# Rework of the state-space gate: where the SiLU of the normalised residual meets the scan output, and how the result is transposed into the residual

A Trainium2 kernel in Tile, reviewed for correctness before it was run.

## The reference

~~~python
import numpy as np
import jax
import jax.numpy as jnp
def _softmax(x, axis=-1):
    return jax.nn.softmax(x, axis=axis)
def _gelu(x):
    return jax.nn.gelu(x, approximate=True)
def _silu(x):
    return jax.nn.silu(x)
def _sigmoid(x):
    return jax.nn.sigmoid(x)
def _layernorm(x, axis=-1, eps=1e-05):
    m = jnp.mean(x, axis=axis, keepdims=True)
    v = jnp.var(x, axis=axis, keepdims=True)
    return (x - m) / jnp.sqrt(v + eps)
def _scatter_add(tgt, idx, src, axis=0):
    return tgt.at[idx].add(src)
def _segment_sum(src, seg, n):
    return jax.ops.segment_sum(src, seg, n)
kernel_name = 'mk_decoder_preln_d1_seqx_r4_34af18'
def setup_inputs(seed: int=0):
    np.random.seed(seed)
    _w = jnp.asarray
    def _rec_inputs():
        import jax
        import jax.numpy as jnp
        _rk = jax.random.key(seed)
        x = 2.818e-05 + 1 * jax.random.normal(jax.random.fold_in(_rk, 1), (4, 512, 512), jnp.float32)
        _lenS = 512 - jax.random.randint(jax.random.fold_in(_rk, 7), (4,), 0, max(1, 512 // 4) + 1, jnp.int32)
        _lenS2 = 512 - jax.random.randint(jax.random.fold_in(_rk, 8), (4,), 0, max(1, 512 // 4) + 1, jnp.int32)
        _ctx_1024P = jax.random.normal(jax.random.fold_in(_rk, 11), (4, 16, 256), jnp.float32)
        _ctx_1024c = jax.random.dirichlet(jax.random.fold_in(_rk, 511), 0.3 * jnp.ones((16,), jnp.float32), (4, 512))
        _ctx_1024t = jnp.einsum('bsk,bkd->bsd', _ctx_1024c, _ctx_1024P)
        _ctx_1024t = _ctx_1024t * jax.lax.rsqrt(jnp.mean(jnp.square(_ctx_1024t)) + 1e-12) * 0.953939
        ctx_1024 = 7.22013e-05 + 1.00017 * (_ctx_1024t + 0.3 * jax.random.normal(jax.random.fold_in(_rk, 611), (4, 512, 256), jnp.float32))
        return (x, ctx_1024)
    x, ctx_1024 = _rec_inputs()
    def _L0_attn_setup():
        import jax, jax.numpy as jnp
        import numpy as np
        D_MODEL = 512
        N_HEADS = 16
        N_KV_HEADS = 2
        D_HEAD = D_MODEL // N_HEADS
        N_GROUPS = N_HEADS // N_KV_HEADS
        B, T = (2, 512)
        key = jax.random.key(seed)
        ks = jax.random.split(key, 9)
        s = 0.02
        return {'x': jax.random.normal(ks[0], (B, T, D_MODEL), jnp.float32), 'Wq': jax.random.normal(ks[1], (D_MODEL, N_HEADS * D_HEAD), jnp.float32) * s, 'bq': jnp.zeros((N_HEADS * D_HEAD,), jnp.float32), 'Wk': jax.random.normal(ks[2], (D_MODEL, N_KV_HEADS * D_HEAD), jnp.float32) * s, 'bk': jnp.zeros((N_KV_HEADS * D_HEAD,), jnp.float32), 'Wv': jax.random.normal(ks[3], (D_MODEL, N_KV_HEADS * D_HEAD), jnp.float32) * s, 'bv': jnp.zeros((N_KV_HEADS * D_HEAD,), jnp.float32), 'Wo': jax.random.normal(ks[4], (D_MODEL, D_MODEL), jnp.float32) * s, 'bo': jnp.zeros((D_MODEL,), jnp.float32)}
    _L0_attn_all = _L0_attn_setup()
    _L0_attn_in = {k: v for k, v in _L0_attn_all.items() if k in ('Wq', 'bq', 'Wk', 'bk', 'Wv', 'bv', 'Wo', 'bo')}
    del _L0_attn_all
    def _L0_xattn_setup():
        import jax, jax.numpy as jnp
        import numpy as np
        B_, L_, D_MODEL = (4, 512, 256)
        D_STATE, D_CONV, EXPAND = (16, 4, 2)
        D_INNER = EXPAND * D_MODEL
        DT_RANK = (D_MODEL + 15) // 16
        def silu(x):
            return x * jax.nn.sigmoid(x)
        key = jax.random.key(seed)
        ks = jax.random.split(key, 10)
        f32 = jnp.float32
        hidden_states = jax.random.normal(ks[0], (B_, L_, D_MODEL), dtype=f32)
        z = jax.random.normal(ks[1], (B_, D_INNER, L_), dtype=f32)
        in_proj_w = jax.random.normal(ks[2], (D_INNER, D_MODEL), dtype=f32) * 0.02
        conv_w = jax.random.normal(ks[3], (D_INNER, 1, D_CONV), dtype=f32) * 0.1
        conv_b = jax.random.normal(ks[4], (D_INNER,), dtype=f32) * 0.02
        x_proj_w = jax.random.normal(ks[5], (DT_RANK + 2 * D_STATE, D_INNER), dtype=f32) * 0.02
        dt_proj_w = jax.random.uniform(ks[6], (D_INNER, DT_RANK), dtype=f32, minval=-DT_RANK ** (-0.5), maxval=DT_RANK ** (-0.5))
        dt = jnp.exp(jax.random.uniform(ks[7], (D_INNER,), dtype=f32, minval=np.log(0.001), maxval=np.log(0.1)))
        dt_proj_b = jnp.log(jnp.expm1(dt))
        A_log = jnp.log(jnp.broadcast_to(jnp.arange(1, D_STATE + 1, dtype=f32), (D_INNER, D_STATE)))
        D = jnp.ones((D_INNER,), f32)
        return {'hidden_states': hidden_states, 'z': z, 'in_proj_w': in_proj_w, 'conv_w': conv_w, 'conv_b': conv_b, 'x_proj_w': x_proj_w, 'dt_proj_w': dt_proj_w, 'dt_proj_b': dt_proj_b, 'A_log': A_log, 'D': D}
    _L0_xattn_all = _L0_xattn_setup()
    _L0_xattn_in = {k: v for k, v in _L0_xattn_all.items() if k in ('in_proj_w', 'conv_w', 'conv_b', 'x_proj_w', 'dt_proj_w', 'dt_proj_b', 'A_log', 'D')}
    del _L0_xattn_all
    def _L0_ffn_setup():
        import jax, jax.numpy as jnp
        import numpy as np
        HIDDEN = 512
        MOE_INTER = 256
        SHARED_INTER = 1024
        N_EXPERTS = 16
        TOP_K = 2
        N_GROUP = 4
        TOPK_GROUP = 2
        NORM_TOPK_PROB = True
        ROUTED_SCALING = 1.0
        def relu2(x):
            r = jax.nn.relu(x)
            return r * r
        def _get_topk_indices(scores, e_bias):
            T, E = scores.shape
            s = scores + e_bias[None, :]
            gsz = E // N_GROUP
            group_scores = jax.lax.top_k(s.reshape(T, N_GROUP, gsz), 2)[0].sum(-1)
            group_idx = jax.lax.top_k(group_scores, TOPK_GROUP)[1]
            group_mask = jnp.zeros((T, N_GROUP), dtype=bool).at[jnp.arange(T)[:, None], group_idx].set(True)
            score_mask = jnp.repeat(group_mask, gsz, axis=1)
            masked = jnp.where(score_mask, s, 0.0)
            topk_indices = jax.lax.top_k(masked, TOP_K)[1]
            return jax.lax.stop_gradient(topk_indices)
        def _router(x_flat, router_weight, e_bias):
            logits = jnp.einsum('th,eh->te', x_flat.astype(jnp.float32), router_weight.astype(jnp.float32))
            scores = jax.nn.sigmoid(logits)
            topk_indices = _get_topk_indices(scores, e_bias)
            topk_weights = jnp.take_along_axis(scores, topk_indices, axis=1)
            if NORM_TOPK_PROB:
                topk_weights = topk_weights / (topk_weights.sum(-1, keepdims=True) + 1e-20)
            return (topk_indices, topk_weights * ROUTED_SCALING)
        key = jax.random.key(seed)
        ks = jax.random.split(key, 6)
        s = 0.02
        hidden_states = jax.random.normal(ks[0], (1, 512, HIDDEN), dtype=jnp.float32)
        router_weight = jax.random.normal(ks[1], (N_EXPERTS, HIDDEN), dtype=jnp.float32) * s
        e_bias = jnp.zeros((N_EXPERTS,), dtype=jnp.float32)
        w_up = jax.random.normal(ks[2], (N_EXPERTS, HIDDEN, MOE_INTER), dtype=jnp.float32) * s
        w_down = jax.random.normal(ks[3], (N_EXPERTS, MOE_INTER, HIDDEN), dtype=jnp.float32) * s
        shared_up = jax.random.normal(ks[4], (HIDDEN, SHARED_INTER), dtype=jnp.float32) * s
        shared_down = jax.random.normal(ks[5], (SHARED_INTER, HIDDEN), dtype=jnp.float32) * s
        return {'hidden_states': hidden_states, 'router_weight': router_weight, 'e_bias': e_bias, 'w_up': w_up, 'w_down': w_down, 'shared_up': shared_up, 'shared_down': shared_down}
    _L0_ffn_all = _L0_ffn_setup()
    _L0_ffn_in = {k: v for k, v in _L0_ffn_all.items() if k in ('router_weight', 'e_bias', 'w_up', 'w_down', 'shared_up', 'shared_down')}
    del _L0_ffn_all
    return {'x': x, 'ctx_1024': ctx_1024, 'L0_attn_Wq': _L0_attn_in['Wq'], 'L0_attn_bq': _L0_attn_in['bq'], 'L0_attn_Wk': _L0_attn_in['Wk'], 'L0_attn_bk': _L0_attn_in['bk'], 'L0_attn_Wv': _L0_attn_in['Wv'], 'L0_attn_bv': _L0_attn_in['bv'], 'L0_attn_Wo': _L0_attn_in['Wo'], 'L0_attn_bo': _L0_attn_in['bo'], 'L0_xattn_in_proj_w': _L0_xattn_in['in_proj_w'], 'L0_xattn_conv_w': _L0_xattn_in['conv_w'], 'L0_xattn_conv_b': _L0_xattn_in['conv_b'], 'L0_xattn_x_proj_w': _L0_xattn_in['x_proj_w'], 'L0_xattn_dt_proj_w': _L0_xattn_in['dt_proj_w'], 'L0_xattn_dt_proj_b': _L0_xattn_in['dt_proj_b'], 'L0_xattn_A_log': _L0_xattn_in['A_log'], 'L0_xattn_D': _L0_xattn_in['D'], 'L0_ffn_router_weight': _L0_ffn_in['router_weight'], 'L0_ffn_e_bias': _L0_ffn_in['e_bias'], 'L0_ffn_w_up': _L0_ffn_in['w_up'], 'L0_ffn_w_down': _L0_ffn_in['w_down'], 'L0_ffn_shared_up': _L0_ffn_in['shared_up'], 'L0_ffn_shared_down': _L0_ffn_in['shared_down']}
def reference(x, ctx_1024, L0_attn_Wq, L0_attn_bq, L0_attn_Wk, L0_attn_bk, L0_attn_Wv, L0_attn_bv, L0_attn_Wo, L0_attn_bo, L0_xattn_in_proj_w, L0_xattn_conv_w, L0_xattn_conv_b, L0_xattn_x_proj_w, L0_xattn_dt_proj_w, L0_xattn_dt_proj_b, L0_xattn_A_log, L0_xattn_D, L0_ffn_router_weight, L0_ffn_e_bias, L0_ffn_w_up, L0_ffn_w_down, L0_ffn_shared_up, L0_ffn_shared_down):
    import jax
    import jax.numpy as jnp
    def _L0_attn_ref(x, Wq, bq, Wk, bk, Wv, bv, Wo, bo):
        import jax, jax.numpy as jnp
        import numpy as np
        D_MODEL = 512
        N_HEADS = 16
        N_KV_HEADS = 2
        D_HEAD = D_MODEL // N_HEADS
        N_GROUPS = N_HEADS // N_KV_HEADS
        B, T = (2, 512)
        Bx, Tx, C = x.shape
        Q = (x @ Wq + bq).reshape(Bx, Tx, N_HEADS, D_HEAD)
        K = (x @ Wk + bk).reshape(Bx, Tx, N_KV_HEADS, D_HEAD)
        V = (x @ Wv + bv).reshape(Bx, Tx, N_KV_HEADS, D_HEAD)
        Qg = Q.reshape(Bx, Tx, N_KV_HEADS, N_GROUPS, D_HEAD)
        scale = jnp.sqrt(jnp.float32(D_HEAD))
        scores = jnp.einsum('bqkgd,bskd->bkgqs', Qg, K) / scale
        causal = jnp.triu(jnp.ones((Tx, Tx), bool), k=1)
        scores = jnp.where(causal, -jnp.inf, scores)
        attn = jax.nn.softmax(scores, axis=-1)
        out = jnp.einsum('bkgqs,bskd->bqkgd', attn, V).reshape(Bx, Tx, C)
        return out @ Wo + bo
    def _L0_xattn_ref(hidden_states, z, in_proj_w, conv_w, conv_b, x_proj_w, dt_proj_w, dt_proj_b, A_log, D):
        import jax, jax.numpy as jnp
        import numpy as np
        B_, L_, D_MODEL = (4, 512, 256)
        D_STATE, D_CONV, EXPAND = (16, 4, 2)
        D_INNER = EXPAND * D_MODEL
        DT_RANK = (D_MODEL + 15) // 16
        def silu(x):
            return x * jax.nn.sigmoid(x)
        Bsz, L, _ = hidden_states.shape
        d_inner, _, d_conv = conv_w.shape
        dt_rank = dt_proj_w.shape[1]
        d_state = A_log.shape[1]
        x = jnp.einsum('bld,ed->bel', hidden_states, in_proj_w)
        xc = jax.lax.conv_general_dilated(x, conv_w, window_strides=(1,), padding=[(d_conv - 1, 0)], feature_group_count=d_inner, dimension_numbers=('NCH', 'OIH', 'NCH'))
        x = silu(xc + conv_b[None, :, None])
        x_dbl = jnp.einsum('bdl,ed->bel', x, x_proj_w)
        dt_low, Bm, Cm = jnp.split(x_dbl, [dt_rank, dt_rank + d_state], axis=1)
        dt = jnp.einsum('brl,dr->bdl', dt_low, dt_proj_w)
        dt = jax.nn.softplus(dt + dt_proj_b[None, :, None])
        A = -jnp.exp(A_log)
        dt_t = jnp.moveaxis(dt, -1, 0)
        B_t = jnp.moveaxis(Bm, -1, 0)
        C_t = jnp.moveaxis(Cm, -1, 0)
        u_t = jnp.moveaxis(x, -1, 0)
        def step(state, inp):
            d, b, c, u = inp
            dA = jnp.exp(d[..., None] * A)
            state = state * dA + (d * u)[..., None] * b[:, None, :]
            y = jnp.einsum('bdn,bn->bd', state, c)
            return (state, y)
        state0 = jnp.zeros((Bsz, d_inner, d_state), x.dtype)
        _, ys = jax.lax.scan(step, state0, (dt_t, B_t, C_t, u_t))
        y = jnp.moveaxis(ys, 0, 2)
        y = y + D[None, :, None] * x
        y = y * silu(z)
        return jnp.swapaxes(y, 1, 2)
    def _L0_ffn_ref(hidden_states, router_weight, e_bias, w_up, w_down, shared_up, shared_down):
        import jax, jax.numpy as jnp
        import numpy as np
        HIDDEN = 512
        MOE_INTER = 256
        SHARED_INTER = 1024
        N_EXPERTS = 16
        TOP_K = 2
        N_GROUP = 4
        TOPK_GROUP = 2
        NORM_TOPK_PROB = True
        ROUTED_SCALING = 1.0
        def relu2(x):
            r = jax.nn.relu(x)
            return r * r
        def _get_topk_indices(scores, e_bias):
            T, E = scores.shape
            s = scores + e_bias[None, :]
            gsz = E // N_GROUP
            group_scores = jax.lax.top_k(s.reshape(T, N_GROUP, gsz), 2)[0].sum(-1)
            group_idx = jax.lax.top_k(group_scores, TOPK_GROUP)[1]
            group_mask = jnp.zeros((T, N_GROUP), dtype=bool).at[jnp.arange(T)[:, None], group_idx].set(True)
            score_mask = jnp.repeat(group_mask, gsz, axis=1)
            masked = jnp.where(score_mask, s, 0.0)
            topk_indices = jax.lax.top_k(masked, TOP_K)[1]
            return jax.lax.stop_gradient(topk_indices)
        def _router(x_flat, router_weight, e_bias):
            logits = jnp.einsum('th,eh->te', x_flat.astype(jnp.float32), router_weight.astype(jnp.float32))
            scores = jax.nn.sigmoid(logits)
            topk_indices = _get_topk_indices(scores, e_bias)
            topk_weights = jnp.take_along_axis(scores, topk_indices, axis=1)
            if NORM_TOPK_PROB:
                topk_weights = topk_weights / (topk_weights.sum(-1, keepdims=True) + 1e-20)
            return (topk_indices, topk_weights * ROUTED_SCALING)
        orig_shape = hidden_states.shape
        x = hidden_states.reshape(-1, HIDDEN)
        T = x.shape[0]
        topk_indices, topk_weights = _router(x, router_weight, e_bias)
        combine = jnp.zeros((T, N_EXPERTS), dtype=topk_weights.dtype).at[jnp.arange(T)[:, None], topk_indices].add(topk_weights)
        h1 = jnp.einsum('th,ehi->tei', x, w_up)
        a = relu2(h1) * combine[:, :, None]
        routed = jnp.einsum('tei,eih->th', a, w_down)
        shared = relu2(hidden_states @ shared_up) @ shared_down
        return routed.reshape(orig_shape) + shared
    x = x + _L0_attn_ref(_layernorm(x, axis=-1), L0_attn_Wq, L0_attn_bq, L0_attn_Wk, L0_attn_bk, L0_attn_Wv, L0_attn_bv, L0_attn_Wo, L0_attn_bo)
    x = x + _L0_xattn_ref(ctx_1024, _layernorm(x, axis=-1), L0_xattn_in_proj_w, L0_xattn_conv_w, L0_xattn_conv_b, L0_xattn_x_proj_w, L0_xattn_dt_proj_w, L0_xattn_dt_proj_b, L0_xattn_A_log, L0_xattn_D)
    x = x + _L0_ffn_ref(_layernorm(x, axis=-1), L0_ffn_router_weight, L0_ffn_e_bias, L0_ffn_w_up, L0_ffn_w_down, L0_ffn_shared_up, L0_ffn_shared_down)
    return x
_drawn_inputs = setup_inputs
def setup_inputs(seed=0):
    import zlib
    import numpy as np
    out = dict(_drawn_inputs(seed))
    spreads = {'L0_attn_bq': (0.0, 0.8),
     'L0_attn_bk': (0.0, 2.0),
     'L0_attn_bv': (0.0, 0.1),
     'L0_attn_bo': (0.0, 0.1),
     'L0_xattn_D': (1.0, 0.6),
     'L0_ffn_e_bias': (0.0, 0.8)}
    factors = {'ctx_1024': 2.755,
     'L0_attn_Wq': 8.0,
     'L0_attn_Wk': 8.0,
     'L0_xattn_in_proj_w': 2.769,
     'L0_xattn_conv_w': 2.804,
     'L0_xattn_conv_b': 7.76,
     'L0_xattn_x_proj_w': 8.0,
     'L0_xattn_dt_proj_w': 8.0,
     'L0_xattn_dt_proj_b': 8.0,
     'L0_xattn_A_log': 8.0,
     'L0_ffn_router_weight': 8.0,
     'L0_ffn_w_up': 8.0,
     'L0_ffn_w_down': 8.0,
     'L0_ffn_shared_up': 8.0,
     'L0_ffn_shared_down': 8.0}
    for name, (base, spread) in spreads.items():
        noise = np.random.default_rng([zlib.crc32(name.encode()), seed]).standard_normal(out[name].shape)
        drawn = base * np.exp(spread * noise) if base else spread * noise
        out[name] = jnp.asarray(drawn.astype(out[name].dtype))
    for name, factor in factors.items():
        out[name] = (out[name] * factor).astype(out[name].dtype)
    return out
~~~

## The kernel before

This version gave wrong values:

~~~text
output 0 (4, 512, 512): relative error 1.267e+00 (under 2e-2 is asked for); farthest at (3, 85, 165): 12944.4404296875 for 1394.959228515625
~~~

~~~python
import math
from contextlib import ExitStack
import concourse.bass as bass
import concourse.tile as tile
from concourse import mybir
from concourse.bass import ts
from concourse.masks import make_causal_mask, make_identity
from concourse._compat import with_exitstack
F32 = mybir.dt.float32
AF = mybir.ActivationFunctionType
ALU = mybir.AluOpType
AX = mybir.AxisListType
PSUM = bass.MemoryType.PSUM
DRAM = bass.MemoryType.DRAM
P = 128
NEG = -1.0e30
LOWER = -3.0e38
@with_exitstack
def decoder_layer(
    ctx: ExitStack,
    tc: tile.TileContext,
    x: bass.AP,
    ctxT: bass.AP,
    wq: bass.AP,
    bq: bass.AP,
    wk: bass.AP,
    bk: bass.AP,
    wv: bass.AP,
    bv: bass.AP,
    wo: bass.AP,
    bo: bass.AP,
    in_projT: bass.AP,
    conv_w: bass.AP,
    conv_b: bass.AP,
    x_projT: bass.AP,
    dt_projT: bass.AP,
    dt_b: bass.AP,
    a_log: bass.AP,
    d_skip: bass.AP,
    routerT: bass.AP,
    e_bias: bass.AP,
    w_up: bass.AP,
    w_down: bass.AP,
    shared_up: bass.AP,
    shared_down: bass.AP,
    out: bass.AP,
):
    nc = tc.nc
    B, S, D = x.shape
    NT = S // P
    ND = D // P
    DH = 32
    NH = D // DH
    NKV = wk.shape[1] // DH
    HPT = P // DH
    GRP = NH // NKV
    DC = ctxT.shape[1]
    NDC = DC // P
    DI = in_projT.shape[1]
    NI = DI // P
    NS = a_log.shape[1]
    DR = dt_projT.shape[0]
    NX = x_projT.shape[1]
    TAPS = conv_w.shape[1]
    G = 4
    NE = w_up.shape[0]
    MI = w_up.shape[2]
    NM = MI // P
    NSH = shared_up.shape[1] // MI
    NG = 4
    EG = NE // NG
    EPS = 1e-5
    const = ctx.enter_context(tc.tile_pool(name="const", bufs=1))
    small = ctx.enter_context(tc.tile_pool(name="small", bufs=4))
    dram = ctx.enter_context(tc.tile_pool(name="dram", bufs=2, space=DRAM))
    ident = const.tile([P, P], F32, name="ident")
    make_identity(nc, ident)
    xres = const.tile([P, B, NT, D], F32, name="xres")
    def load_x(b):
        nc.sync.dma_start(xres[:, b], x[b].rearrange("(t p) d -> p t d", p=P))
    def layernorm(b, dst):
        mv = small.tile([P, NT, 2], F32, tag="mv", name=f"mv{b}")
        for t in range(NT):
            st = small.tile([P, 6], F32, tag="st", name=f"st{b}_{t}")
            nc.vector.bn_stats(st, xres[:, b, t, :])
            nc.vector.bn_aggr(mv[:, t, :], st)
        var = small.tile([P, NT], F32, tag="var", name=f"var{b}")
        nc.vector.tensor_scalar(var, mv[:, :, 1], EPS, None, ALU.add)
        std = small.tile([P, NT], F32, tag="std", name=f"std{b}")
        nc.scalar.activation(std, var, AF.Sqrt)
        r0 = small.tile([P, NT], F32, tag="r0", name=f"r0{b}")
        nc.vector.reciprocal(r0, std)
        q = small.tile([P, NT], F32, tag="q", name=f"q{b}")
        nc.vector.tensor_tensor(q, r0, r0, ALU.mult)
        nc.vector.tensor_tensor(q, q, var, ALU.mult)
        nc.vector.tensor_scalar(q, q, -0.5, 1.5, ALU.mult, ALU.add)
        rstd = small.tile([P, NT], F32, tag="rstd", name=f"rstd{b}")
        nc.vector.tensor_tensor(rstd, r0, q, ALU.mult)
        for t in range(NT):
            nc.vector.tensor_scalar(
                dst[:, t, :], xres[:, b, t, :], mv[:, t, 0:1], rstd[:, t : t + 1],
                ALU.subtract, ALU.mult,
            )
    def attention():
        with ExitStack() as es:
            w = es.enter_context(tc.tile_pool(name="a_w", bufs=1))
            p2 = es.enter_context(tc.tile_pool(name="a_2", bufs=2))
            p3 = es.enter_context(tc.tile_pool(name="a_3", bufs=3))
            ps_sc = es.enter_context(tc.tile_pool(name="a_sc", bufs=2, space=PSUM))
            ps_pt = es.enter_context(tc.tile_pool(name="a_pt", bufs=2, space=PSUM))
            ps_av = es.enter_context(tc.tile_pool(name="a_av", bufs=1, space=PSUM))
            ps_o = es.enter_context(tc.tile_pool(name="a_o", bufs=1, space=PSUM))
            load_x(0)
            wq_sb = w.tile([P, ND, D], F32, name="wq_sb")
            nc.sync.dma_start(wq_sb, wq.rearrange("(k p) m -> p k m", p=P))
            wk_sb = w.tile([P, ND, NKV, DH], F32, name="wk_sb")
            nc.scalar.dma_start(wk_sb, wk.rearrange("(k p) (v d) -> p k v d", p=P, d=DH))
            wv_sb = w.tile([P, ND, NKV * DH], F32, name="wv_sb")
            nc.scalar.dma_start(wv_sb, wv.rearrange("(k p) m -> p k m", p=P))
            wo_sb = w.tile([P, ND, D], F32, name="wo_sb")
            nc.scalar.dma_start(wo_sb, wo.rearrange("(k p) m -> p k m", p=P))
            bq_sb = w.tile([P, ND], F32, name="bq_sb")
            bk_sb = w.tile([P, NKV], F32, name="bk_sb")
            with nc.allow_non_contiguous_dma(reason="biases, a few hundred elements"):
                nc.scalar.dma_start(bq_sb, bq.rearrange("(m p) -> p m", p=P))
                for r in range(HPT):
                    nc.scalar.dma_start(
                        bk_sb[r * DH : (r + 1) * DH, :], bk.rearrange("(v d) -> d v", d=DH)
                    )
            bv_sb = w.tile([P, NKV * DH], F32, name="bv_sb")
            nc.scalar.dma_start(bv_sb, bv.partition_broadcast(P))
            bo_sb = w.tile([P, D], F32, name="bo_sb")
            nc.scalar.dma_start(bo_sb, bo.partition_broadcast(P))
            for b in range(1, B):
                load_x(b)
            wk_rep = w.tile([P, ND, NKV, HPT, DH], F32, name="wk_rep")
            for r in range(HPT):
                nc.gpsimd.tensor_copy(wk_rep[:, :, :, r, :], wk_sb)
            cmask = w.tile([P, P], F32, name="cmask")
            make_causal_mask(nc, cmask, NEG)
            scale = 1.0 / math.sqrt(DH)
            def project(b):
                xn = p2.tile([P, NT, D], F32, tag="xn", name=f"xn{b}")
                layernorm(b, xn)
                for t in range(NT):
                    nc.gpsimd.tensor_tensor(xres[:, b, t, :], xres[:, b, t, :], bo_sb, ALU.add)
                xnT = p2.tile([P, ND, S], F32, tag="xnT", name=f"xnT{b}")
                for f2 in range(ND // 2):
                    ps = ps_sc.tile([P, 2, S], F32, tag="sc", name=f"xt{b}_{f2}")
                    for j in range(2):
                        for t in range(NT):
                            nc.tensor.transpose(ps[:, j, ts(t, P)], xn[:, t, ts(2 * f2 + j, P)], ident)
                    nc.scalar.copy(xnT[:, 2 * f2, :], ps[:, 0, :])
                    nc.vector.tensor_copy(xnT[:, 2 * f2 + 1, :], ps[:, 1, :])
                kT = p2.tile([P, NKV, S], F32, tag="kT", name=f"kT{b}")
                ps = ps_sc.tile([P, 2, S], F32, tag="sc", name=f"kp{b}")
                for v in range(NKV):
                    for k in range(ND):
                        nc.tensor.matmul(
                            ps[:, v, :], wk_rep[:, k, v].rearrange("p r d -> p (r d)"), xnT[:, k, :],
                            start=(k == 0), stop=(k == ND - 1),
                        )
                for v in range(NKV):
                    nc.scalar.activation(kT[:, v, :], ps[:, v, :], AF.Identity, bias=bk_sb[:, v : v + 1])
                qT = p2.tile([P, ND, S], F32, tag="qT", name=f"qT{b}")
                for m2 in range(ND // 2):
                    ps = ps_sc.tile([P, 2, S], F32, tag="sc", name=f"qp{b}_{m2}")
                    for j in range(2):
                        m = 2 * m2 + j
                        for k in range(ND):
                            nc.tensor.matmul(
                                ps[:, j, :], wq_sb[:, k, ts(m, P)], xnT[:, k, :],
                                start=(k == 0), stop=(k == ND - 1),
                            )
                    for j in range(2):
                        m = 2 * m2 + j
                        nc.vector.tensor_scalar(
                            qT[:, m, :], ps[:, j, :], bq_sb[:, m : m + 1], scale, ALU.add, ALU.mult
                        )
                v_sb = p2.tile([P, NT, NKV * DH], F32, tag="v", name=f"v{b}")
                ps = ps_o.tile([P, S], F32, tag="o", name=f"vp{b}")
                for t in range(NT):
                    for k in range(ND):
                        nc.tensor.matmul(
                            ps[:, ts(t, NKV * DH)], xnT[:, k, ts(t, P)], wv_sb[:, k, :],
                            start=(k == 0), stop=(k == ND - 1),
                        )
                nc.vector.tensor_tensor(
                    v_sb,
                    ps[:, : NT * NKV * DH].rearrange("p (t m) -> p t m", t=NT),
                    bv_sb.unsqueeze(1).to_broadcast([P, NT, NKV * DH]),
                    ALU.add,
                )
                return qT, kT, v_sb
            def scores(b, qt, hp, qT, kT, rs):
                kl = (qt + 1) * P
                sc = ps_sc.tile([P, 2, S], F32, tag="sc", name=f"sc{b}_{qt}_{hp}")
                for j in range(2):
                    h = 2 * hp + j
                    r0 = (h % HPT) * DH
                    nc.tensor.matmul(
                        sc[:, j, :kl],
                        qT[r0 : r0 + DH, h // HPT, ts(qt, P)],
                        kT[r0 : r0 + DH, h // GRP, :kl],
                        start=True, stop=True,
                    )
                nc.vector.tensor_tensor(
                    sc[:, :, qt * P : kl], sc[:, :, qt * P : kl],
                    cmask.unsqueeze(1).to_broadcast([P, 2, P]), ALU.add,
                )
                nmx = small.tile([P, 2], F32, tag="nmx", name=f"nmx{b}_{qt}_{hp}")
                nc.vector.tensor_reduce(nmx, sc[:, :, :kl], AX.X, ALU.max, negate=True)
                pr = p3.tile([P, 2, S], F32, tag="pr", name=f"pr{b}_{qt}_{hp}")
                for j in range(2):
                    nc.scalar.activation(
                        pr[:, j, :kl], sc[:, j, :kl], AF.Exp, bias=nmx[:, j : j + 1],
                        accum_out=rs[:, 2 * hp + j : 2 * hp + j + 1],
                    )
                return pr
            def weigh(b, qt, hp, pr, v_sb, av):
                kl = (qt + 1) * P
                pts = []
                for j in range(2):
                    pt = ps_pt.tile([P, S], F32, tag="pt", name=f"pt{b}_{qt}_{hp}_{j}")
                    for kt in range(qt + 1):
                        nc.tensor.transpose(pt[:, ts(kt, P)], pr[:, j, ts(kt, P)], ident)
                    prT = p3.tile([P, S], F32, tag="prT", name=f"prT{b}_{qt}_{hp}_{j}", bufs=4)
                    if j == 0:
                        nc.vector.tensor_copy(prT[:, :kl], pt[:, :kl])
                    else:
                        nc.scalar.copy(prT[:, :kl], pt[:, :kl])
                    pts.append(prT)
                for j in range(2):
                    h = 2 * hp + j
                    v0 = (h // GRP) * DH
                    for kt in range(qt + 1):
                        nc.tensor.matmul(
                            av[:, h * DH : (h + 1) * DH], pts[j][:, ts(kt, P)], v_sb[:, kt, v0 : v0 + DH],
                            start=(kt == 0), stop=(kt == qt),
                        )
            def project_out(b, qt, av, rs):
                rinv = small.tile([P, NH], F32, tag="rinv", name=f"rinv{b}_{qt}")
                nc.vector.reciprocal(rinv, rs)
                at = p2.tile([P, NH, DH], F32, tag="at", name=f"at{b}_{qt}")
                nc.vector.tensor_tensor(
                    at, av.rearrange("p (h d) -> p h d", d=DH),
                    rinv.unsqueeze(2).to_broadcast([P, NH, DH]), ALU.mult,
                )
                atf = at.rearrange("p h d -> p (h d)")
                ps = ps_o.tile([P, S], F32, tag="o", name=f"atp{b}_{qt}")
                for f in range(ND):
                    nc.tensor.transpose(ps[:, ts(f, P)], atf[:, ts(f, P)], ident)
                aT = p2.tile([P, ND, P], F32, tag="aT", name=f"aT{b}_{qt}")
                nc.scalar.copy(aT.rearrange("p f t -> p (f t)"), ps)
                po = ps_o.tile([P, S], F32, tag="o", name=f"po{b}_{qt}")
                for f in range(ND):
                    nc.tensor.matmul(po, aT[:, f, :], wo_sb[:, f, :], start=(f == 0), stop=(f == ND - 1))
                nc.vector.tensor_tensor(xres[:, b, qt, :], po, xres[:, b, qt, :], ALU.add)
            steps = []
            for b in range(B):
                for qt in range(NT):
                    for hp in range(NH // 2):
                        steps.append((b, qt, hp))
            qkv, row = {}, {}
            pending, closing = None, None
            for b, qt, hp in steps:
                if (qt, hp) == (0, 0):
                    qkv[b] = project(b)
                qT, kT, v_sb = qkv[b]
                if hp == 0:
                    row[b, qt] = (
                        ps_av.tile([P, S], F32, tag="av", name=f"av{b}_{qt}"),
                        small.tile([P, NH], F32, tag="rs", name=f"rs{b}_{qt}"),
                    )
                pr = scores(b, qt, hp, qT, kT, row[b, qt][1])
                if pending is not None:
                    pb, pq, ph, ppr = pending
                    weigh(pb, pq, ph, ppr, qkv[pb][2], row[pb, pq][0])
                    if ph == NH // 2 - 1:
                        project_out(pb, pq, *row[pb, pq])
                pending = (b, qt, hp, pr)
            pb, pq, ph, ppr = pending
            weigh(pb, pq, ph, ppr, qkv[pb][2], row[pb, pq][0])
            project_out(pb, pq, *row[pb, pq])
    def state_space():
        with ExitStack() as es:
            w = es.enter_context(tc.tile_pool(name="s_w", bufs=1))
            p1 = es.enter_context(tc.tile_pool(name="s_1", bufs=1))
            p2 = es.enter_context(tc.tile_pool(name="s_2", bufs=2))
            p3 = es.enter_context(tc.tile_pool(name="s_3", bufs=3))
            ps_m = es.enter_context(tc.tile_pool(name="s_m", bufs=4, space=PSUM))
            ps_y = es.enter_context(tc.tile_pool(name="s_y", bufs=1, space=PSUM))
            wi_sb = w.tile([P, NDC, DI], F32, name="wi_sb")
            nc.sync.dma_start(wi_sb, in_projT.rearrange("(k p) m -> p k m", p=P))
            wx_sb = w.tile([P, NI, NX], F32, name="wx_sb")
            wt_sb = w.tile([DR, DI], F32, name="wt_sb")
            cw_sb = w.tile([P, NI, TAPS], F32, name="cw_sb")
            a_sb = w.tile([P, NI, NS], F32, name="a_sb")
            cb_sb = w.tile([P, NI], F32, name="cb_sb")
            tb_sb = w.tile([P, NI], F32, name="tb_sb")
            ds_sb = w.tile([P, NI], F32, name="ds_sb")
            with nc.allow_non_contiguous_dma(reason="small weights of a channel"):
                nc.scalar.dma_start(wx_sb, x_projT.rearrange("(k p) m -> p k m", p=P))
                nc.scalar.dma_start(wt_sb, dt_projT)
                nc.scalar.dma_start(cw_sb, conv_w.rearrange("(i p) k -> p i k", p=P))
                nc.scalar.dma_start(a_sb, a_log.rearrange("(i p) n -> p i n", p=P))
                nc.scalar.dma_start(cb_sb, conv_b.rearrange("(i p) -> p i", p=P))
                nc.scalar.dma_start(tb_sb, dt_b.rearrange("(i p) -> p i", p=P))
                nc.scalar.dma_start(ds_sb, d_skip.rearrange("(i p) -> p i", p=P))
            nc.scalar.activation(a_sb, a_sb, AF.Exp)
            nc.vector.tensor_scalar(a_sb, a_sb, -1.0, None, ALU.mult)
            taps = w.tile([P, NI, TAPS, P], F32, name="taps")
            skip = w.tile([P, NI, P], F32, name="skip")
            for i in range(NI):
                for k in range(TAPS):
                    nc.vector.tensor_scalar(taps[:, i, k, :], ident, cw_sb[:, i, k : k + 1], None, ALU.mult)
                nc.vector.tensor_scalar(skip[:, i, :], ident, ds_sb[:, i : i + 1], None, ALU.mult)
            def prepare(b):
                cT = p1.tile([P, NDC, S], F32, tag="cT", name=f"cT{b}")
                nc.sync.dma_start(cT, ctxT[b].rearrange("(k p) l -> p k l", p=P))
                u = p1.tile([P, NI, S], F32, tag="u", name=f"u{b}")
                for i in range(NI):
                    ps = ps_m.tile([P, S], F32, tag="m", name=f"xi{b}_{i}")
                    for k in range(NDC):
                        nc.tensor.matmul(
                            ps, wi_sb[:, k, ts(i, P)], cT[:, k, :], start=(k == 0), stop=(k == NDC - 1)
                        )
                    xp = p2.tile([P, TAPS - 1 + S], F32, tag="xp", name=f"xp{b}_{i}")
                    nc.gpsimd.memset(xp[:, : TAPS - 1], 0.0)
                    nc.scalar.copy(xp[:, TAPS - 1 :], ps)
                    pc = ps_m.tile([P, S], F32, tag="m", name=f"xc{b}_{i}")
                    for k in range(TAPS):
                        nc.tensor.matmul(
                            pc, taps[:, i, k, :], xp[:, k : k + S], start=(k == 0), stop=(k == TAPS - 1)
                        )
                    nc.scalar.activation(u[:, i, :], pc, AF.Silu, bias=cb_sb[:, i : i + 1])
                px = ps_m.tile([P, S], F32, tag="m", name=f"xd{b}")
                for i in range(NI):
                    nc.tensor.matmul(px[:NX], wx_sb[:, i, :], u[:, i, :], start=(i == 0), stop=(i == NI - 1))
                xd = p1.tile([NX, S], F32, tag="xd", name=f"xd_sb{b}")
                nc.scalar.copy(xd, px[:NX])
                bc = dram.tile([2 * NS, S], F32, tag="bc", name=f"bc{b}")
                nc.sync.dma_start(bc, xd[DR : DR + 2 * NS, :])
                z = p1.tile([P, NI, S], F32, tag="z", name=f"z{b}")
                dt = p2.tile([P, NI, S], F32, tag="dt", name=f"dt{b}")
                for i in range(NI):
                    pd = ps_m.tile([P, S], F32, tag="m", name=f"pd{b}_{i}")
                    nc.tensor.matmul(pd, wt_sb[:, ts(i, P)], xd[:DR, :], start=True, stop=True)
                    nc.scalar.activation(z[:, i, :], pd, AF.Abs, bias=tb_sb[:, i : i + 1])
                    nc.scalar.activation(dt[:, i, :], pd, AF.Relu, bias=tb_sb[:, i : i + 1])
                zf, dtf = (a.rearrange("p i l -> p (i l)") for a in (z, dt))
                nc.scalar.activation(zf, zf, AF.Exp, scale=-1.0)
                for i in range(0, NI * S, NI * S // 2):
                    zh, dh = zf[:, i : i + NI * S // 2], dtf[:, i : i + NI * S // 2]
                    ln = p1.tile([P, NI * S // 2], F32, tag="ln", name=f"ln{b}_{i}")
                    nc.scalar.activation(ln, zh, AF.Ln, bias=1.0)
                    w1 = p1.tile([P, NI * S // 2], F32, tag="w1", name=f"w1{b}_{i}")
                    nc.vector.tensor_scalar(w1, zh, 1.0, -1.0, ALU.add, ALU.add)
                    nc.gpsimd.tensor_tensor(zh, zh, w1, ALU.subtract)
                    nc.gpsimd.tensor_tensor(dh, dh, zh, ALU.add)
                    nc.vector.scalar_tensor_tensor(ln, w1, 0.0, ln, ALU.is_gt, ALU.mult)
                    nc.gpsimd.tensor_tensor(dh, dh, ln, ALU.add)
                du = p2.tile([P, NI, S], F32, tag="du", name=f"du{b}")
                nc.gpsimd.tensor_tensor(du.rearrange("p i l -> p (i l)"), dtf, u.rearrange("p i l -> p (i l)"), ALU.mult)
                return u, dt, du, bc
            def spread(b, g, bc):
                bg = p2.tile([P, G, S], F32, tag="bg", name=f"bg{b}_{g}")
                cg = p2.tile([P, G, S], F32, tag="cg", name=f"cg{b}_{g}")
                nc.sync.dma_start(bg, bc[g * G : (g + 1) * G, :].partition_broadcast(P))
                nc.sync.dma_start(cg, bc[NS + g * G : NS + (g + 1) * G, :].partition_broadcast(P))
                return bg, cg
            def scan(b, u, dt, du, bc):
                y = ps_y.tile([P, NI, S], F32, tag="y", name=f"y{b}")
                for i in range(NI):
                    nc.tensor.matmul(y[:, i, :], skip[:, i, :], u[:, i, :], start=True, stop=False)
                for g in range(NS // G):
                    bg, cg = spread(b, g, bc)
                    for i in range(NI):
                        da = p3.tile([P, G, S], F32, tag="da", name=f"da{b}_{g}_{i}")
                        for n in range(G):
                            nc.scalar.activation(
                                da[:, n, :], dt[:, i, :], AF.Exp, scale=a_sb[:, i, g * G + n : g * G + n + 1]
                            )
                        nc.gpsimd.memset(da[:, :, 0:1], 0.0)
                        db = p3.tile([P, G, S], F32, tag="db", name=f"db{b}_{g}_{i}")
                        nc.gpsimd.tensor_tensor(
                            db, bg, du[:, i, :].unsqueeze(1).to_broadcast([P, G, S]), ALU.mult
                        )
                        dbf = db.rearrange("p n l -> p (n l)")
                        nc.vector.tensor_tensor_scan(
                            dbf, da.rearrange("p n l -> p (n l)"), dbf, 0.0, ALU.mult, ALU.add
                        )
                        nc.vector.tensor_tensor(db, db, cg, ALU.mult)
                        for n in range(G):
                            nc.tensor.matmul(
                                y[:, i, :], ident, db[:, n, :],
                                start=False, stop=(g == NS // G - 1 and n == G - 1),
                            )
                return y
            def finish(b, y):
                ysb = p1.tile([P, NI, S], F32, tag="z", name=f"ysb{b}")
                for i in range(NI):
                    nc.scalar.copy(ysb[:, i, :], y[:, i, :])
                zn = p1.tile([P, NT, D], F32, tag="zn", name=f"zn{b}")
                layernorm(b, zn)
                nc.scalar.activation(
                    zn.rearrange("p t d -> p (t d)"), zn.rearrange("p t d -> p (t d)"), AF.Silu
                )
                for t in range(NT):
                    ps = ps_m.tile([P, S], F32, tag="m", name=f"yt{b}_{t}")
                    for i in range(NI):
                        nc.tensor.transpose(ps[:, ts(i, P)], ysb[:, i, ts(t, P)], ident)
                    nc.vector.tensor_tensor(zn[:, t, :], ps, zn[:, t, :], ALU.mult)
                    nc.gpsimd.tensor_tensor(xres[:, b, t, :], xres[:, b, t, :], zn[:, t, :], ALU.add)
            ready = prepare(0)
            for b in range(B):
                now = ready
                y = scan(b, *now)
                if b + 1 < B:
                    ready = prepare(b + 1)
                finish(b, y)
    def experts():
        with ExitStack() as es:
            w = es.enter_context(tc.tile_pool(name="e_w", bufs=1))
            wp = es.enter_context(tc.tile_pool(name="e_stream", bufs=4))
            p2 = es.enter_context(tc.tile_pool(name="e_2", bufs=2))
            p3 = es.enter_context(tc.tile_pool(name="e_3", bufs=3))
            rt = es.enter_context(tc.tile_pool(name="e_r", bufs=2))
            ps_a = es.enter_context(tc.tile_pool(name="e_a", bufs=1, space=PSUM))
            ps_h = es.enter_context(tc.tile_pool(name="e_h", bufs=2, space=PSUM))
            ps_c = es.enter_context(tc.tile_pool(name="e_c", bufs=1, space=PSUM))
            ps_m = es.enter_context(tc.tile_pool(name="e_m", bufs=1, space=PSUM))
            rw_sb = w.tile([P, ND, NE], F32, name="rw_sb")
            with nc.allow_non_contiguous_dma(reason="rows of 16 experts"):
                nc.scalar.dma_start(rw_sb, routerT.rearrange("(k p) e -> p k e", p=P))
            eb_sb = w.tile([P, NE], F32, name="eb_sb")
            nc.scalar.dma_start(eb_sb, e_bias.partition_broadcast(P))
            rank_e = w.tile([P, NT, NE], F32, name="rank_e")
            nc.gpsimd.iota(rank_e, [[0, NT], [-1, NE]], base=NE, channel_multiplier=0,
                           allow_small_or_imprecise_dtypes=True)
            rank_g = w.tile([P, NT, NG], F32, name="rank_g")
            nc.gpsimd.iota(rank_g, [[0, NT], [-1, NG]], base=NG, channel_multiplier=0,
                           allow_small_or_imprecise_dtypes=True)
            pick = w.tile([NE, NE, P], F32, name="pick")
            nc.gpsimd.memset(pick, 1.0)
            nc.gpsimd.affine_select(
                out=pick, in_=pick, compare_op=ALU.is_equal, fill=0.0, base=0,
                pattern=[[-1, NE], [0, P]], channel_multiplier=1,
            )
            def first_max(b, src, n, rank, what):
                def rtile(shape, s):
                    return rt.tile(shape, F32, tag=f"{what}{s}", name=f"{what}{s}{b}")
                def wide(a):
                    return a.unsqueeze(2).to_broadcast([P, NT, n])
                mx = rtile([P, NT], "mx")
                nc.vector.tensor_reduce(mx, src, AX.X, ALU.max)
                eq = rtile([P, NT, n], "eq")
                nc.vector.tensor_tensor(eq, src, wide(mx), ALU.is_equal)
                nc.vector.tensor_tensor(eq, eq, rank, ALU.mult)
                top = rtile([P, NT], "top")
                nc.vector.tensor_reduce(top, eq, AX.X, ALU.max)
                oh = rtile([P, NT, n], "oh")
                nc.vector.tensor_tensor(oh, eq, wide(top), ALU.is_equal)
                return oh
            def top_two(b, src, n, rank, what):
                one = first_max(b, src, n, rank, what + "1")
                rest = rt.tile([P, NT, n], F32, tag=what + "rest", name=f"{what}rest{b}")
                nc.vector.scalar_tensor_tensor(rest, one, LOWER, src, ALU.mult, ALU.add)
                two = first_max(b, rest, n, rank, what + "2")
                nc.vector.tensor_tensor(two, one, two, ALU.add)
                return two
            def route(b):
                hn = p2.tile([P, NT, D], F32, tag="hn", name=f"hn{b}", bufs=1)
                layernorm(b, hn)
                hT = p2.tile([P, ND, S], F32, tag="hT", name=f"hT{b}")
                for f in range(ND):
                    ps = ps_m.tile([P, S], F32, tag="m", name=f"ht{b}_{f}")
                    for t in range(NT):
                        nc.tensor.transpose(ps[:, ts(t, P)], hn[:, t, ts(f, P)], ident)
                    nc.vector.tensor_copy(hT[:, f, :], ps)
                ps = ps_m.tile([P, S], F32, tag="m", name=f"lg{b}")
                for t in range(NT):
                    for k in range(ND):
                        nc.tensor.matmul(
                            ps[:, ts(t, NE)], hT[:, k, ts(t, P)], rw_sb[:, k, :],
                            start=(k == 0), stop=(k == ND - 1),
                        )
                def rtile(shape, s):
                    return rt.tile(shape, F32, tag=s, name=f"{s}{b}")
                score = rtile([P, NT, NE], "score")
                nc.scalar.activation(
                    score.rearrange("p t e -> p (t e)"), ps[:, : NT * NE], AF.Sigmoid
                )
                s = rtile([P, NT, NE], "s")
                nc.vector.tensor_tensor(s, score, eb_sb.unsqueeze(1).to_broadcast([P, NT, NE]), ALU.add)
                s4 = s.rearrange("p t (g e) -> p (t g) e", g=NG)
                hi, lo = rtile([P, NT * NG, 2], "hi"), rtile([P, NT * NG, 2], "lo")
                nc.vector.tensor_tensor(hi, s4[:, :, 0:2], s4[:, :, 2:4], ALU.max)
                nc.vector.tensor_tensor(lo, s4[:, :, 0:2], s4[:, :, 2:4], ALU.min)
                m1, m2, m3 = (rtile([P, NT * NG], f"gm{i}") for i in range(3))
                nc.vector.tensor_tensor(m1, hi[:, :, 0], hi[:, :, 1], ALU.max)
                nc.vector.tensor_tensor(m2, hi[:, :, 0], hi[:, :, 1], ALU.min)
                nc.vector.tensor_tensor(m3, lo[:, :, 0], lo[:, :, 1], ALU.max)
                nc.vector.tensor_tensor(m2, m2, m3, ALU.max)
                gs = rtile([P, NT, NG], "gs")
                nc.vector.tensor_tensor(gs.rearrange("p t g -> p (t g)"), m1, m2, ALU.add)
                gmask = top_two(b, gs, NG, rank_g, "g")
                masked = rtile([P, NT, NE], "masked")
                nc.vector.tensor_tensor(
                    masked.rearrange("p t (g e) -> p (t g) e", g=NG), s4,
                    gmask.rearrange("p t g -> p (t g)").unsqueeze(2).to_broadcast([P, NT * NG, EG]),
                    ALU.mult,
                )
                chosen = top_two(b, masked, NE, rank_e, "e")
                comb = rtile([P, NT, NE], "comb")
                nc.vector.tensor_tensor(comb, chosen, score, ALU.mult)
                den = rtile([P, NT], "den")
                nc.vector.tensor_reduce(den, comb, AX.X, ALU.add)
                nc.vector.tensor_scalar(den, den, 1e-20, None, ALU.add)
                nc.vector.reciprocal(den, den)
                nc.vector.tensor_tensor(comb, comb, den.unsqueeze(2).to_broadcast([P, NT, NE]), ALU.mult)
                pt = ps_m.tile([P, S], F32, tag="m", name=f"ct{b}")
                for t in range(NT):
                    nc.tensor.transpose(pt[:NE, ts(t, P)], comb[:, t, :], ident)
                combT = p2.tile([NE, S], F32, tag="combT", name=f"combT{b}")
                nc.scalar.copy(combT, pt[:NE, :])
                return hT, combT
            def load(b, e):
                wu = wp.tile([P, ND, MI], F32, tag="wu", name=f"wu{b}_{e}")
                wd = wp.tile([P, NM, D], F32, tag="wd", name=f"wd{b}_{e}")
                if e < NE:
                    up, down = w_up[e], w_down[e]
                else:
                    up, down = shared_up[:, ts(e - NE, MI)], shared_down[ts(e - NE, MI), :]
                nc.sync.dma_start(wu, up.rearrange("(k p) m -> p k m", p=P))
                nc.sync.dma_start(wd, down.rearrange("(k p) m -> p k m", p=P))
                return wu, wd
            def rise(b, e, wu, hT, combT):
                a = p3.tile([P, NM, S], F32, tag="a", name=f"a{b}_{e}")
                if e < NE:
                    cb = ps_c.tile([P, S], F32, tag="cb", name=f"cb{b}_{e}")
                    nc.tensor.matmul(cb, pick[:, e, :], combT, start=True, stop=True)
                for m in range(NM):
                    ph = ps_h.tile([P, S], F32, tag="h", name=f"ph{b}_{e}_{m}")
                    for k in range(ND):
                        nc.tensor.matmul(
                            ph, wu[:, k, ts(m, P)], hT[:, k, :], start=(k == 0), stop=(k == ND - 1)
                        )
                    r = p3.tile([P, S], F32, tag="r", name=f"r{b}_{e}_{m}")
                    nc.scalar.activation(r, ph, AF.Relu)
                    if e < NE:
                        rc = p3.tile([P, S], F32, tag="rc", name=f"rc{b}_{e}_{m}")
                        nc.vector.tensor_tensor(rc, r, cb, ALU.mult)
                        nc.gpsimd.tensor_tensor(a[:, m, :], r, rc, ALU.mult)
                    else:
                        nc.gpsimd.tensor_tensor(a[:, m, :], r, r, ALU.mult)
                return a
            NL = NE + NSH
            def fall(e, a, wd, acc):
                for t in range(NT):
                    for m in range(NM):
                        nc.tensor.matmul(
                            acc[:, t, :], a[:, m, ts(t, P)], wd[:, m, :],
                            start=(e == 0 and m == 0), stop=(e == NL - 1 and m == NM - 1),
                        )
            def finish(b, acc):
                for t in range(NT):
                    o = p3.tile([P, D], F32, tag="o", name=f"o{b}_{t}")
                    nc.vector.tensor_tensor(o, acc[:, t, :], xres[:, b, t, :], ALU.add)
                    nc.scalar.dma_start(out[b, ts(t, P), :], o)
            ready = route(0)
            pending = None
            for b in range(B):
                hT, combT = ready
                acc = None
                for e in range(NL):
                    wu, wd = load(b, e)
                    a = rise(b, e, wu, hT, combT)
                    if pending is not None:
                        pb, pe, pa, pwd, pacc = pending
                        fall(pe, pa, pwd, pacc)
                        if pe == NL - 1:
                            finish(pb, pacc)
                    if acc is None:
                        acc = ps_a.tile([P, NT, D], F32, tag="acc", name=f"acc{b}")
                    pending = (b, e, a, wd, acc)
                    if e == NL // 2 and b + 1 < B:
                        ready = route(b + 1)
            pb, pe, pa, pwd, pacc = pending
            fall(pe, pa, pwd, pacc)
            finish(pb, pacc)
    attention()
    state_space()
    experts()
_INS = [
    "x", "ctx_1024T", "L0_attn_Wq", "L0_attn_bq", "L0_attn_Wk", "L0_attn_bk", "L0_attn_Wv",
    "L0_attn_bv", "L0_attn_Wo", "L0_attn_bo", "L0_xattn_in_proj_wT", "L0_xattn_conv_w",
    "L0_xattn_conv_b", "L0_xattn_x_proj_wT", "L0_xattn_dt_proj_wT", "L0_xattn_dt_proj_b",
    "L0_xattn_A_log", "L0_xattn_D", "L0_ffn_router_weightT", "L0_ffn_e_bias", "L0_ffn_w_up",
    "L0_ffn_w_down", "L0_ffn_shared_up", "L0_ffn_shared_down",
]
_OUTS = [((4, 512, 512), "float32")]
def kernel(**inputs):
    import numpy as _np
    import concourse.bacc as _bacc
    import concourse.tile as _tile
    from concourse import mybir as _mybir
    from concourse.bass_utils import run_bass_kernel_spmd as _run
    nc = _bacc.Bacc("TRN2", target_bir_lowering=False, num_devices=1)
    arrays, args = {}, []
    for name in _INS:
        a = _np.asarray(inputs[name] if name in inputs else inputs[name[:-1]])
        if name not in inputs:
            a = _np.swapaxes(a, -1, -2)
        if name == "L0_xattn_conv_w":
            a = a.reshape(a.shape[0], a.shape[2])
        a = _np.ascontiguousarray(a)
        arrays[f"in_{name}_dram"] = a
        args.append(
            nc.dram_tensor(f"in_{name}_dram", a.shape, _mybir.dt.from_np(a.dtype), kind="ExternalInput").ap()
        )
    for i, (shape, dtype) in enumerate(_OUTS):
        dt = _mybir.dt.from_np(_np.dtype(dtype))
        args.append(nc.dram_tensor(f"out_{i}_dram", shape, dt, kind="ExternalOutput").ap())
    with _tile.TileContext(nc) as tc:
        decoder_layer(tc, *args)
    r = _run(nc, [arrays], core_ids=[0])
    got = tuple(r.results[0][f"out_{i}_dram"] for i in range(len(_OUTS)))
    return got[0]
~~~

## The change

The reference passes the layernormed residual as `z`, indexed channel by position, and multiplies it into `y` before swapping the axes. The new `finish` therefore gates the scan output in its own layout, reading `y` from PSUM and writing the product over `zn`. It then transposes the product on TensorE and adds it to `xres` straight from PSUM. The staging copy `ysb` and the GpSimd add are no longer needed.

~~~diff
--- before.py
+++ after.py
@@ -397,22 +397,20 @@
                                 start=False, stop=(g == NS // G - 1 and n == G - 1),
                             )
                 return y
             def finish(b, y):
-                ysb = p1.tile([P, NI, S], F32, tag="z", name=f"ysb{b}")
-                for i in range(NI):
-                    nc.scalar.copy(ysb[:, i, :], y[:, i, :])
                 zn = p1.tile([P, NT, D], F32, tag="zn", name=f"zn{b}")
                 layernorm(b, zn)
                 nc.scalar.activation(
                     zn.rearrange("p t d -> p (t d)"), zn.rearrange("p t d -> p (t d)"), AF.Silu
                 )
+                for i in range(NI):
+                    nc.vector.tensor_tensor(zn[:, i, :], y[:, i, :], zn[:, i, :], ALU.mult)
                 for t in range(NT):
                     ps = ps_m.tile([P, S], F32, tag="m", name=f"yt{b}_{t}")
                     for i in range(NI):
-                        nc.tensor.transpose(ps[:, ts(i, P)], ysb[:, i, ts(t, P)], ident)
-                    nc.vector.tensor_tensor(zn[:, t, :], ps, zn[:, t, :], ALU.mult)
-                    nc.gpsimd.tensor_tensor(xres[:, b, t, :], xres[:, b, t, :], zn[:, t, :], ALU.add)
+                        nc.tensor.transpose(ps[:, ts(i, P)], zn[:, i, ts(t, P)], ident)
+                    nc.vector.tensor_tensor(xres[:, b, t, :], ps, xres[:, b, t, :], ALU.add)
             ready = prepare(0)
             for b in range(B):
                 now = ready
                 y = scan(b, *now)
~~~

## The check

The check is the build for the chip, then a run in the instruction-level simulator with its race detector on. The run must end, and the outputs must be finite and agree with the reference within bounds. The ways it can end:

A. it passes
B. a data race: two accesses to the same memory (SBUF, PSUM or DRAM) that nothing orders, a PSUM bank conflict among them
C. a semaphore race: a wait that different increments can meet, or an increment or clear that is not ordered with a wait and can change what the wait sees
D. deadlock or hang: instructions wait on each other for ever, whether the build finds the cycle, the simulator stops, or the run times out
E. NaN or inf turns up in an output or on the way
F. wrong values: finite, but they differ from the reference by more than the check allows
G. a read of memory that was never written or still holds another tile's data, or an access out of bounds
H. the build refuses the kernel: no space, an operand or instruction that the hardware rules do not allow, or a check of the builder such as low-precision accumulation
I. the chip stops the program with an error

## The review, before the run

**Gate layout (the point of the change).** The reference computes `y * silu(z)` with `y` as [b, channel, l] and `z = _layernorm(x)` as [b, 512, 512]. Row r of the normalised residual therefore gates channel r, and its feature index is read as position l. In the kernel, `zn[p, t, :]` holds token t*128+p and `y[p, i, :]` holds channel i*128+p. With NI = NT = 4 and S = D = 512, `zn[:, i, :]` times `y[:, i, :]` is exactly that product.

The old code transposed `y` first and then multiplied by the untransposed `zn`. That gates with the wrong axis and accounts for an error of order one.

**Transpose and residual.** `ps[:, ts(i, P)]` receives the transpose of `zn[:, i, ts(t, P)]`, so rows are positions of block t and columns are channels of block i. This matches `jnp.swapaxes(y, 1, 2)` and the layout of `xres[:, b, t, :]`.

**Order on `zn`.** Layernorm writes all four blocks, SiLU runs in place, four VectorE multiplies run in place, and 16 PE transposes read. All accesses are on one tracked tile, so Tile derives the waits. The in-place multiply has identical input and output patterns. The next batch's `zn` has one slot and waits for the transposes.

**Order on `xres`.** `layernorm(b, zn)` reads `xres[:, b]` before any final add writes it. Every `ps` depends on all four `zn` blocks, so no block is updated before all statistics are taken.

**PSUM.** `s_m` takes 4 banks and `s_y` takes 4, which is 8 of 8 and unchanged. Each new VectorE instruction has one PSUM operand and one SBUF operand. That respects the limit of one PSUM tensor input in the Trainium skill, "PSUM — Partial Sum Buffer". `y` is read only after its last accumulating matmul. The next batch's `skip` matmuls wait for the multiplies to release the single slot.

**Accumulation in `y`.** Each channel block i owns one bank. The only `start=True` in it is the `skip` matmul, followed by 16 accumulating matmuls (4 groups of 4 states). No other group clears that bank.

**Slots and deadlock.** Tag `z` now serves only `z{b}`, so one dependency disappears. `y` is held a little longer, through layernorm and SiLU. Those need only `xres`, `small` tiles and `zn`, none of which waits for `scan(b+1)`. `prepare(b+1)` is written before `finish(b)`, so the order of `m` tiles is as before. SBUF does not grow, since `ysb` shared the slot of `z`.

**Rest of the state-space block, since the earlier version was wrong and could hide a second fault.**
- The conv padding of 3 and the tap order match the reference.
- The split 16/16/16 of `xd` matches `jnp.split`.
- Softplus is relu(v) + log1p(exp(-|v|)), with `w1` recovering the part lost in 1+z. Tiny `dt` therefore keeps its relative precision, which matters because |A| reaches 16^8 ≈ 4.3e9.
- `da[:, :, 0:1] = 0` resets the flattened scan at each of the G states.

**Attention.** Head h uses KV head h // 8, and keys are replicated on four partition groups. Bias is added before the scale, and `bo` is added after the layernorm has read `xres`. The heads' groups in `av` run one after another in the bank, so a later start never interrupts an open group.

**Experts.** Second-best of four is `max(min(hi), max(lo))`, which is right. Ties go to the lowest index, as in `top_k`. Masked entries are zero as in the reference, so negative chosen scores lose to them in the same way. The weights use `score` without bias. The four shared chunks cover 1024 columns.

**Least trusted place.** The router picks are discrete, so a near tie could flip under fp32 differences accumulated through the scan. With errors near 1e-5 and score gaps of order 0.1 to 1, a flip among 2048 tokens is unlikely. A single one would cost about the tolerance at worst.

Chances: A 90%, B 1%, C 0.5%, D 1.5%, E 1%, F 4.5%, G 0.5%, H 0.5%, I 0.5%.

Forecast: A

## The result

The version passed the check.

## Why

**The gate's axes.** This decides the result. The reference passes `_layernorm(x, axis=-1)` as `z`, multiplies `y * silu(z)` with `y` as channel by position, and only then swaps axes. Row c of the normalised residual therefore gates channel c, and its feature index serves as position.

The new line is `nc.vector.tensor_tensor(zn[:, i, :], y[:, i, :], zn[:, i, :], ALU.mult)`. On partition p it pairs channel i*128+p of `y` with row i*128+p of `zn`, over 512 positions against 512 features. Both sides are 512 by 512, so no shape check could tell the two pairings apart.

The earlier version transposed `y` first and multiplied by untransposed `zn`, which gates with z[l, c] in place of z[c, l]. It failed with relative error 1.267e+00. The diff touches only `finish`, and the new version passed. The two runs together place the fault in `finish`, and the index argument names it.

**The transpose.** `nc.tensor.transpose(ps[:, ts(i, P)], zn[:, i, ts(t, P)], ident)` puts positions of block t on partitions and channels of block i in columns, as `xres[:, b, t, :]` needs. Swapping i and t in the source slice alone would move whole 128-blocks and give finite wrong values; swapping them in the destination slice alone would write one block of `ps` four times and leave the other three unwritten (neither was run).

**Order on `zn` and `xres`.** ScalarE applies SiLU in place, VectorE multiplies in place, and TensorE reads. All three act on one tracked tile, so Tile derives the waits. Each `ps` needs all four `zn` blocks, and each block needs its layernorm. The final add, `nc.vector.tensor_tensor(xres[:, b, t, :], ps, xres[:, b, t, :], ALU.add)`, therefore follows every read of the old residual.

**The accumulator `y`.** Bank i gets one `start=True`, the `skip` matmul, then 4 groups of 4 accumulating matmuls. The new multiplies read `y` after the last of these. Tag `y` has one slot, so the next batch's `skip` matmuls wait until the four multiplies release it. Those multiplies wait on layernorm and SiLU, which need nothing from the next scan, so no cycle closes.

**Engines and banks.** The old residual add ran on GpSimd with SBUF operands. The new one reads `ps`, so it had to move. Left on GpSimd it would have been refused, since that engine cannot touch PSUM (not run). Both new VectorE instructions take one PSUM and one SBUF input. Pools `s_m` and `s_y` use 4 + 4 banks of 8, as before.

**Slots.** `ysb` shared tag `z` with the softplus temporary. Its removal takes away a wait and adds no memory.

**Not settled.** The error of the passing run is not shown, so the margin is unknown, and so is whether any router pick differed from the reference. The diff also drops `ysb` and moves an add to another engine. No run separates those from the axis repair, though by reading they do not alter the values. No timing is shown.

## On a chip

The Trainium skill's "ScalarE: Activation LUTs" measures `exp` at up to 165 ULP, and in this code such differences pass through a 512-step scan into discrete router picks. Nothing shown measures that effect on this kernel.

## The review in hindsight

The review forecast A and was right. The deciding step was its first paragraph, which wrote out the reference's indices, noticed that z's row acts as the channel, and matched this to partition and block of `zn` and `y`. It then looked through the rest of the layer for a second fault, which was needed because the earlier failure could have hidden one.

One weak spot is the router paragraph. "With errors near 1e-5 and score gaps of order 0.1 to 1" and "A single one would cost about the tolerance at worst" are estimates with no number from the code or a run behind them. The pass does not confirm them, since the measured error is not printed.

## What to carry to other kernels

When two operands are square, shapes cannot expose a swapped axis. Write the reference's index of each operand beside the partition, block and column of the tile before trusting an elementwise step placed before or after a transpose.

When an add is changed to read its operand straight from PSUM, check its engine: GpSimd cannot access PSUM, and a VectorE instruction may take at most one tensor input from there. Then check that whatever now holds a single-slot accumulator longer does not itself wait for that accumulator's next user.
